# Rework of the Q/K split across GpSimd, ScalarE and VectorE, with scores shifted in place in PSUM and a new slot schedule

A Trainium2 kernel in raw Bass, reviewed for correctness before it was run.

## The reference

~~~python
import numpy as np
import jax
import jax.numpy as jnp
def _softmax(x, axis=-1):
    return jax.nn.softmax(x, axis=axis)
def _gelu(x):
    return jax.nn.gelu(x, approximate=True)
def _silu(x):
    return jax.nn.silu(x)
def _sigmoid(x):
    return jax.nn.sigmoid(x)
def _layernorm(x, axis=-1, eps=1e-5):
    m = jnp.mean(x, axis=axis, keepdims=True)
    v = jnp.var(x, axis=axis, keepdims=True)
    return (x - m) / jnp.sqrt(v + eps)
def _scatter_add(tgt, idx, src, axis=0):
    return tgt.at[idx].add(src)
def _segment_sum(src, seg, n):
    return jax.ops.segment_sum(src, seg, n)
kernel_name = 'mk_adj_preln_d1_adj_512_c73bf2'
def setup_inputs(seed: int = 0):
    np.random.seed(seed)
    _w = jnp.asarray
    def _rec_inputs():
        import jax
        import jax.numpy as jnp
        _gk = jax.random.key(seed)
        x = -0.0002928 + 1 * jax.random.normal(jax.random.fold_in(_gk, 1), (16, 1024, 512), jnp.float32)
        _w = (1.0 + jnp.arange(1024, dtype=jnp.float32)) ** -0.5
        _w = _w / _w.mean()
        _pij = jnp.clip(0.0078125 * _w[:, None] * _w[None, :], 0.0, 1.0)
        _a = jax.random.uniform(jax.random.fold_in(_gk, 2), (1024, 1024)) < _pij
        _a = jnp.logical_or(_a, jnp.eye(1024, dtype=bool))
        _af = _a.astype(jnp.float32)
        adj = _af
        return x, adj
    x, adj = _rec_inputs()
    def _L0_gnn_setup():
        import jax, jax.numpy as jnp
        import numpy as np
        B, N, D = (4, 2048, 512)
        H, HD = (8, 64)
        key = jax.random.key(seed)
        ks = jax.random.split(key, 6)
        x = jax.random.normal(ks[0], (B, N, D), dtype=jnp.float32)
        adj = (jax.random.uniform(ks[1], (N, N)) < 0.1).astype(jnp.float32)
        adj = jnp.maximum(adj, jnp.eye(N, dtype=jnp.float32))
        s = 0.02
        Wq = jax.random.normal(ks[2], (D, H * HD), dtype=jnp.float32) * s
        Wk = jax.random.normal(ks[3], (D, H * HD), dtype=jnp.float32) * s
        Wv = jax.random.normal(ks[4], (D, H * HD), dtype=jnp.float32) * s
        bq = jnp.zeros((H * HD,), dtype=jnp.float32)
        bk = jnp.zeros((H * HD,), dtype=jnp.float32)
        bv = jnp.zeros((H * HD,), dtype=jnp.float32)
        return {'x': x, 'adj': adj, 'Wq': Wq, 'bq': bq, 'Wk': Wk, 'bk': bk, 'Wv': Wv, 'bv': bv}
    _L0_gnn_all = _L0_gnn_setup()
    _L0_gnn_in = {k: v for k, v in _L0_gnn_all.items() if k in ('Wq', 'bq', 'Wk', 'bk', 'Wv', 'bv', )}
    del _L0_gnn_all
    return {
        "x": x,
        "adj": adj,
        "L0_gnn_Wq": _L0_gnn_in["Wq"],
        "L0_gnn_bq": _L0_gnn_in["bq"],
        "L0_gnn_Wk": _L0_gnn_in["Wk"],
        "L0_gnn_bk": _L0_gnn_in["bk"],
        "L0_gnn_Wv": _L0_gnn_in["Wv"],
        "L0_gnn_bv": _L0_gnn_in["bv"],
    }
def reference(x, adj, L0_gnn_Wq, L0_gnn_bq, L0_gnn_Wk, L0_gnn_bk, L0_gnn_Wv, L0_gnn_bv):
    import jax
    import jax.numpy as jnp
    def _L0_gnn_ref(x, adj, Wq, bq, Wk, bk, Wv, bv):
        import jax, jax.numpy as jnp
        import numpy as np
        B, N, D = (4, 2048, 512)
        H, HD = (8, 64)
        b, n, _ = x.shape
        q = (x @ Wq + bq).reshape(b, n, H, HD)
        k = (x @ Wk + bk).reshape(b, n, H, HD)
        v = (x @ Wv + bv).reshape(b, n, H, HD)
        scores = jnp.einsum('bihd,bjhd->bhij', q, k) / jnp.sqrt(jnp.float32(HD))
        mask = jnp.where(adj == 0, jnp.float32(-1000000000.0), jnp.float32(0.0))
        scores = scores + mask[None, None, :, :]
        weights = jax.nn.softmax(scores, axis=-1)
        out = jnp.einsum('bhij,bjhd->bihd', weights, v)
        return out.reshape(b, n, H * HD)
    h = jnp.maximum(_layernorm(x, axis=-1), 0.0)
    x = x + _L0_gnn_ref(h, adj, L0_gnn_Wq, L0_gnn_bq, L0_gnn_Wk, L0_gnn_bk, L0_gnn_Wv, L0_gnn_bv)
    return x
_drawn_inputs = setup_inputs
def setup_inputs(seed=0):
    import zlib
    import numpy as np
    out = dict(_drawn_inputs(seed))
    spreads = {'L0_gnn_bq': (0.0, 0.8), 'L0_gnn_bk': (0.0, 0.8), 'L0_gnn_bv': (0.0, 0.1)}
    factors = {'L0_gnn_Wq': 7.476, 'L0_gnn_Wk': 6.99}
    for name, (base, spread) in spreads.items():
        noise = np.random.default_rng([zlib.crc32(name.encode()), seed]).standard_normal(out[name].shape)
        drawn = base * np.exp(spread * noise) if base else spread * noise
        out[name] = jnp.asarray(drawn.astype(out[name].dtype))
    for name, factor in factors.items():
        out[name] = (out[name] * factor).astype(out[name].dtype)
    return out
~~~

## The kernel before

This version passed the check below.

~~~python
from contextlib import ExitStack
import numpy as np
import concourse.bass as bass
from concourse import mybir
F32 = mybir.dt.float32
F32R = mybir.dt.float32r
BF16 = mybir.dt.bfloat16
ALU = mybir.AluOpType
ACT = mybir.ActivationFunctionType
AX = mybir.AxisListType
P = 128
B, N, D, H = 16, 1024, 512, 8
HD = D // H
C = D // P
NB = N // P
PAIRS = H // 2
GROUPS = 2 * H
GB = NB // 2
UNITS = GROUPS * NB
SBLOCKS = H * NB
SCALE = float(HD) ** -0.5
EPS = 1e-5
MASKED = 1.0e9
HALF = N // 2
RING = 8
LEAD = 5
LAG = 2
QK_AT = {32 * p + s: (p, k) for p in range(PAIRS) for k, s in enumerate((5, 7, 13, 15))}
HT_SLOTS = (80, 84, 86, 88, 92, 94, 96, 100)
HT_AT = {s: t for t, s in enumerate(HT_SLOTS)}
STATS_AT = {s - 4: t for t, s in enumerate(HT_SLOTS)}
V_FROM = UNITS - 6
V_AT = {V_FROM + j: (1, j) for j in range(6)} | {0: (0, 6), 1: (0, 7)}
V_SPLIT_AT = {s + 1: v for s, v in V_AT.items() if s + 1 < UNITS} | {0: (0, 5)}
XLN = 3
XLN_USES = [len(range(r, NB, XLN)) for r in range(XLN)]
def some(n):
    return not (isinstance(n, int) and n <= 0)
def adj_preln_kernel(nc, x, adj, Wq, bq, Wk, bk, Wv, bv, out):
    with ExitStack() as ctx:
        def sb(name, shape, dt=F32):
            return ctx.enter_context(nc.sbuf_tensor(name, shape, dt))
        def sem(name):
            return ctx.enter_context(nc.semaphore(name))
        wqk_dram = nc.dram_tensor("wqk_split", [PAIRS, P, 2 * C * 2 * P], F32, kind="Internal").ap()
        probs = sb("probs", [P, RING, N])
        mask = sb("mask", [P, NB, N], BF16)
        hT = sb("hT", [P, 2, C, N], F32R)
        vs = sb("vs", [P, NB, H, 2 * HD], F32R)
        qA = sb("qA", [P, N], F32R)
        k1A = sb("k1A", [P, N], F32R)
        k2A = sb("k2A", [P, N], F32R)
        qB = sb("qB", [P, 2, N], F32R)
        k1B = sb("k1B", [P, 2, N], F32R)
        k2B = sb("k2B", [P, 2, N], F32R)
        wv = sb("wv", [P, 2, C, D], F32R)
        wqk = sb("wqk", [P, 2, C, 2, P], F32R)
        pT = sb("pT", [P, 2, 2, GB * P], F32R)
        oT = sb("oT", [P, GB * P])
        xres = sb("xres", [P, 2, NB, P])
        xln = sb("xln", [P, XLN, D])
        proj = sb("proj", [P, HALF])
        vb = sb("vb", [P, D])
        bv_all = sb("bv_all", [P, D])
        bqk = sb("bqk", [P, 2, PAIRS])
        ident = sb("ident", [P, P])
        y = sb("y", [P, 2, GB, HD])
        negmax = sb("negmax", [P, RING])
        rowsum = sb("rowsum", [P, 2 * RING])
        rinv = sb("rinv", [P, 2, GB])
        bn = sb("bn", [P, XLN, nc.vector.BN_STATS_DIM])
        mv = sb("mv", [P, XLN, 2])
        rstd = sb("rstd", [P, XLN])
        negmean = sb("negmean", [P, XLN])
        minus_half = sb("minus_half", [P, 1])
        stage = probs[:, 0:6, :].rearrange("p a n -> p (a n)").rearrange(
            "p (w c n) -> p w c n", w=3, c=C)
        wqk_stage = vs[:, :, :, :].rearrange("p a h d -> p (a h d)").rearrange(
            "p (r w c l n) -> p r w c l n", r=PAIRS, w=2, c=C, l=2)
        S = ctx.enter_context(nc.psum_tensor("S", [P, 2, N], F32))
        T = ctx.enter_context(nc.psum_tensor("T", [P, 2, GB * P], F32))
        O = ctx.enter_context(nc.psum_tensor("O", [P, GB * P], F32))
        misc = ctx.enter_context(nc.psum_tensor("misc", [P, D], F32))
        w_in, adj_in, b_in = sem("w_in"), sem("adj_in"), sem("b_in")
        wv_split, wqk_split, wqk_stored = sem("wv_split"), sem("wqk_split"), sem("wqk_stored")
        w_hi, w_used = sem("w_hi"), sem("w_used")
        mask_made, mask_zero, consts, ident_zero = sem("mask_made"), sem("mask_zero"), sem("consts"), sem("ident_zero")
        bias_made = sem("bias_made")
        wqk_in = sem("wqk_in")
        xln_in = [sem(f"xln_in{r}") for r in range(XLN)]
        xres_in = [sem(f"xres_in{r}") for r in range(2)]
        stored = [sem(f"stored{r}") for r in range(2)]
        bn_done, mv_done, ln_part, ln_done = sem("bn_done"), sem("mv_done"), sem("ln_part"), sem("ln_done")
        h_turned, h_hi, h_lo = sem("h_turned"), sem("h_hi"), sem("h_lo")
        qk_mm, qk_evac, qk_ready = sem("qk_mm"), sem("qk_evac"), sem("qk_ready")
        v_mm, v_biased, v_hi, v_ready = sem("v_mm"), sem("v_biased"), sem("v_hi"), sem("v_ready")
        scored, shifted, exped = sem("scored"), sem("shifted"), sem("exped")
        turned, p_hi, p_lo, contracted = sem("turned"), sem("p_hi"), sem("p_lo"), sem("contracted")
        o_copied, o_turned, y_summed, y_scaled, y_added = (
            sem("o_copied"), sem("o_turned"), sem("y_summed"), sem("y_scaled"), sem("y_added"))
        dve_passed, gp_passed, sp_passed = sem("dve_passed"), sem("gp_passed"), sem("sp_passed")
        block = ctx.enter_context(nc.Block())
        def qk_buffers(pair, second):
            if not second:
                return qA[:, :], k1A[:, :], k2A[:, :]
            r = pair % 2
            return qB[:, r, :], k1B[:, r, :], k2B[:, r, :]
        def before(b, slot, is_y, last):
            uses = []
            for s in range(slot + 1):
                if s % NB == LAG:
                    uses.append((s, True, y_summed, GROUPS * b + s // NB))
                if s in V_AT and not (last and s >= V_FROM):
                    nxt, j = V_AT[s]
                    uses.append((s, False, v_biased, NB * (b + nxt) + j + 1))
                if s in QK_AT and not (last and QK_AT[s][0] == PAIRS - 1):
                    p, k = QK_AT[s]
                    uses.append((s, False, qk_evac, 4 * (PAIRS * b + p + 1) + k + 1))
                if s in HT_AT and not last:
                    uses.append((s, False, h_lo, NB * (b + 1) + HT_AT[s] + 1))
            at = [n for n, use in enumerate(uses) if use[:2] == (slot, is_y)][0]
            if at == 0:
                return v_biased, NB * b + 6
            return uses[at - 1][2:]
        @block.sync
        def _(sp):
            def load_xln(b, t):
                sp.sem_inc(sp_passed)
                sp.dma_start(xln[:, t % XLN, :], x[b, t * P:(t + 1) * P, :]).then_inc(xln_in[t % XLN], 16)
            def load_xres(b, p):
                sp.sem_inc(sp_passed)
                src = x[b].rearrange("(i t) c -> t i c", t=P)[:, :, p * P:(p + 1) * P]
                sp.dma_start(xres[:, p % 2], src).then_inc(xres_in[p % 2], 16)
            def load_wqk(p):
                sp.dma_start(wqk[:].rearrange("p w c l n -> p (w c l n)").bitcast(F32),
                             wqk_dram[p]).then_inc(wqk_in, 16)
            def store(b, p):
                sp.sem_inc(sp_passed)
                dst = out[b].rearrange("(i t) c -> t i c", t=P)[:, :, p * P:(p + 1) * P]
                sp.dma_start(dst, xres[:, p % 2]).then_inc(stored[p % 2], 16)
            for t in range(XLN):
                sp.dma_start(xln[:, t, :], x[0, t * P:(t + 1) * P, :]).then_inc(xln_in[t], 16)
            for w, src in enumerate((Wq, Wk, Wv)):
                sp.dma_start(stage[:, w], src.rearrange("(c p) n -> p c n", p=P)).then_inc(w_in, 16)
            for w, src in enumerate((bq, bk)):
                sp.dma_start(bqk[:, w, :], src.rearrange("(r p) -> p r", p=P),
                             allow_slow_non_contiguous=True).then_inc(b_in, 16)
            sp.dma_start(bv_all[:], bv.partition_broadcast(P)).then_inc(b_in, 16)
            sp.wait_ge(wqk_split, 4)
            sp.dma_start(wqk_dram.rearrange("r p n -> p r n"),
                         wqk_stage.rearrange("p r w c l n -> p r (w c l n)").bitcast(F32)).then_inc(wqk_stored, 16)
            sp.wait_ge(w_used, 1)
            sp.dma_start(probs[:, :, :], adj.rearrange("(i p) n -> p i n", p=P)).then_inc(adj_in, 16)
            sp.wait_ge(wqk_stored, 16)
            load_wqk(0)
            for t in range(XLN, NB):
                sp.wait_ge(h_turned, t - XLN + 1)
                load_xln(0, t)
            for p in range(2):
                load_xres(0, p)
            sp.wait_ge(qk_mm, 4)
            load_wqk(1)
            def body(b, first=False, last=False):
                for p in range(PAIRS):
                    if not (first and p == 0):
                        sp.wait_ge(y_added, 4 * (PAIRS * b + p))
                        if p == 0:
                            store(b - 1, PAIRS - 1)
                        else:
                            store(b, p - 1)
                        if not (last and p == PAIRS - 1):
                            r = (p + 1) % 2
                            sp.wait_ge(stored[r], 16 * (2 * b + (p + 1) // 2))
                            if p == PAIRS - 1:
                                load_xres(b + 1, 0)
                            else:
                                load_xres(b, p + 1)
                    if not (last and p >= PAIRS - 2):
                        sp.wait_ge(qk_mm, 4 * (PAIRS * b + p + 1) + 4)
                        load_wqk((p + 2) % PAIRS)
                    if last:
                        continue
                    if p == 1:
                        sp.wait_ge(h_turned, NB * (b + 1))
                        for t in range(XLN):
                            load_xln(b + 1, t)
                    if p == 2:
                        for t in range(XLN, NB):
                            sp.wait_ge(h_turned, NB * (b + 1) + t - XLN + 1)
                            load_xln(b + 1, t)
            body(0, first=True)
            with sp.Fori(1, B - 1) as b:
                body(b)
            body(B - 1, last=True)
            sp.wait_ge(y_added, GROUPS * B)
            store(B - 1, PAIRS - 1)
            for r in range(2):
                sp.wait_ge(stored[r], 16 * B * PAIRS // 2)
        @block.gpsimd
        def _(gp):
            gp.memset(ident[:], 0.0).then_inc(ident_zero, 1)
            gp.memset(minus_half[:], -0.5).then_inc(ident_zero, 1)
            gp.wait_ge(ident_zero, 2)
            gp.affine_select(out=ident[:], in_=ident[:], compare_op=ALU.not_equal, fill=1.0, base=0,
                             pattern=[[-1, P]], channel_multiplier=1).then_inc(consts, 1)
            def normalise(b, t):
                r, n = t % XLN, NB * b + t
                gp.wait_ge(mv_done, n + 1)
                gp.sem_inc(gp_passed)
                gp.tensor_scalar(rstd[:, r:r + 1], mv[:, r, 1:2], EPS, None, ALU.add).then_inc(ln_part, 1)
                gp.tensor_scalar(negmean[:, r:r + 1], mv[:, r, 0:1], -1.0, None, ALU.mult).then_inc(ln_part, 1)
                gp.wait_ge(ln_part, 3 * n + 2)
                gp.tensor_tensor(rstd[:, r:r + 1], rstd[:, r:r + 1], minus_half[:], ALU.pow).then_inc(ln_part, 1)
                gp.wait_ge(ln_part, 3 * n + 3)
                gp.sem_inc(gp_passed)
                gp.tensor_scalar(xln[:, r, :], xln[:, r, :], negmean[:, r:r + 1], rstd[:, r:r + 1],
                                 ALU.add, ALU.mult).then_inc(ln_done, 1)
            def split_v(b, j):
                gp.wait_ge(v_hi, NB * b + j + 1)
                v3 = vs[:, j, :, :].bitcast(F32)
                gp.tensor_tensor(vs[:, j, :, HD:], vb[:].rearrange("p (h d) -> p h d", h=H),
                                 v3[:, :, :HD], ALU.subtract).then_inc(v_ready, 1)
            def finish(b, g):
                n, r, p = GROUPS * b + g, g % 2, (g // 4) % 2
                gp.wait_ge(y_summed, n + 1)
                gp.tensor_tensor(y[:, r], y[:, r], rinv[:, r, :].unsqueeze(2).to_broadcast([P, GB, HD]),
                                 ALU.mult).then_inc(y_scaled, 1)
                gp.wait_ge(y_scaled, n + 1)
                if g % 4 == 0:
                    gp.wait_ge(xres_in[p], 16 * (2 * b + (g // 8) + 1))
                cols = HD * ((g // 2) % 2)
                dst = xres[:, p, GB * (g % 2):GB * (g % 2) + GB, cols:cols + HD]
                gp.tensor_tensor(dst, dst, y[:, r], ALU.add).then_inc(y_added, 1)
            for t in range(NB):
                normalise(0, t)
            for j in range(5):
                split_v(0, j)
            def body(b, first=False, last=False):
                for u in range(UNITS):
                    if u in STATS_AT and not last:
                        normalise(b + 1, STATS_AT[u])
                    if u in V_SPLIT_AT and not (last and u > V_FROM):
                        nxt, j = V_SPLIT_AT[u]
                        split_v(b + nxt, j)
                    if u % NB == LAG and not (first and u == LAG):
                        if u == LAG:
                            finish(b - 1, GROUPS - 1)
                        else:
                            finish(b, u // NB - 1)
            body(0, first=True)
            with gp.Fori(1, B - 1) as b:
                body(b)
            body(B - 1, last=True)
            finish(B - 1, GROUPS - 1)
        @block.tensor
        def _(pe):
            def turn_h(b, t, free=None):
                pe.wait_ge(ln_done, NB * b + t + 1)
                if free:
                    pe.wait_ge(*free)
                for c in range(C):
                    mm = pe.transpose(misc[:, c * P:(c + 1) * P], xln[:, t % XLN, c * P:(c + 1) * P], ident[:])
                mm.then_inc(h_turned, 1)
            def project_qk(b, p, k, free):
                w, half = k % 2, k // 2
                pair = PAIRS * b + p
                cols = slice(half * HALF, (half + 1) * HALF)
                pe.wait_ge(h_lo, NB * (b + p // PAIRS) + GB * (half + 1))
                pe.wait_ge(wqk_in, 16 * (pair + 1))
                pe.wait_ge(*free)
                parts = [(c, wl, hl) for c in range(C) for wl, hl in ((0, 0), (0, 1), (1, 0))]
                for n, (c, wl, hl) in enumerate(parts):
                    mm = pe.matmul(misc[:], wqk[:, w, c, wl, :], hT[:, hl, c, cols],
                                   start=n == 0, stop=n == len(parts) - 1)
                mm.then_inc(qk_mm, 1)
            def project_v(b, j, free):
                pe.wait_ge(h_lo, NB * (b + 1))
                pe.wait_ge(*free)
                if isinstance(b, int) and b == 0:
                    pe.wait_ge(wv_split, 1)
                parts = [(c, wl, hl) for c in range(C) for wl, hl in ((0, 0), (1, 0), (0, 1))]
                for n, (c, wl, hl) in enumerate(parts):
                    mm = pe.matmul(misc[:], hT[:, hl, c, j * P:(j + 1) * P], wv[:, wl, c, :],
                                   start=n == 0, stop=n == len(parts) - 1)
                mm.then_inc(v_mm, 1)
            def score(b, s):
                n = SBLOCKS * b + s
                q, k1, k2 = qk_buffers(s // 16, (s // 8) % 2)
                i = s % NB
                pe.wait_ge(qk_ready, 4 * (PAIRS * b + s // 16 + 1))
                if some(n - 1):
                    pe.wait_ge(shifted, n - 1)
                for half in range(2):
                    cols = slice(half * HALF, (half + 1) * HALF)
                    dst = S[:, s % 2, cols]
                    pe.matmul(dst, q[:, i * P:(i + 1) * P], k1[:, cols], start=True, stop=False)
                    mm = pe.matmul(dst, q[:, i * P:(i + 1) * P], k2[:, cols], start=False, stop=True)
                mm.then_inc(scored, 1)
            def turn_probs(b, u):
                n, g, j = UNITS * b + u, u // NB, u % NB
                if j == 0:
                    pe.wait_ge(exped, GB * (GROUPS * b + g + 1))
                if some(n - 1):
                    pe.wait_ge(p_lo, n - 1)
                for i in range(GB):
                    mm = pe.transpose(T[:, u % 2, i * P:(i + 1) * P],
                                      probs[:, (GB * g + i) % RING, j * P:(j + 1) * P], ident[:])
                mm.then_inc(turned, 1)
            def contract(b, u):
                n, g, j, head = UNITS * b + u, u // NB, u % NB, u // (2 * NB)
                if g == 0:
                    pe.wait_ge(v_ready, NB * b + j + 1)
                if j == 0 and some(GROUPS * b + g):
                    pe.wait_ge(o_copied, GROUPS * b + g)
                pe.wait_ge(p_lo, n + 1)
                for part in range(2):
                    mm = pe.matmul(O[:], vs[:, j, head, :], pT[:, u % 2, part, :],
                                   start=(j == 0 and part == 0), stop=(j == NB - 1 and part == 1))
                mm.then_inc(contracted, 1)
            def turn_out(b, g, free):
                pe.wait_ge(o_copied, GROUPS * b + g + 1)
                pe.wait_ge(*free)
                for i in range(GB):
                    mm = pe.transpose(misc[:, i * P:(i + 1) * P], oT[:, i * P:(i + 1) * P], ident[:])
                mm.then_inc(o_turned, 1)
            pe.wait_ge(consts, 1)
            for t in range(NB):
                turn_h(0, t, (h_lo, t) if t else None)
            for k in range(4):
                project_qk(0, 0, k, (qk_evac, k) if k else (h_lo, NB))
            for s in range(LEAD):
                score(0, s)
            for j in range(6):
                project_v(0, j, (v_biased, j) if j else (qk_evac, 4))
            def body(b, first=False, last=False):
                for u in range(UNITS):
                    if u < LAG:
                        if not first:
                            contract(b - 1, UNITS - LAG + u)
                    else:
                        contract(b, u - LAG)
                    if u == LAG and not first:
                        turn_out(b - 1, GROUPS - 1, before(b, u, True, last))
                    if u > LAG and u % NB == LAG:
                        turn_out(b, u // NB - 1, before(b, u, True, last))
                    turn_probs(b, u)
                    s = (u + 9) // 2
                    if u % 2 and s < SBLOCKS:
                        score(b, s)
                    if u % 2 and s >= SBLOCKS and not last:
                        score(b + 1, s - SBLOCKS)
                    if u in V_AT and not (last and u >= V_FROM):
                        nxt, j = V_AT[u]
                        project_v(b + nxt, j, before(b, u, False, last))
                    if u in QK_AT and not (last and QK_AT[u][0] == PAIRS - 1):
                        p, k = QK_AT[u]
                        project_qk(b, p + 1, k, before(b, u, False, last))
                    if u in HT_AT and not last:
                        turn_h(b + 1, HT_AT[u], before(b, u, False, last))
            body(0, first=True)
            with pe.Fori(1, B - 1) as b:
                body(b)
            body(B - 1, last=True)
            for u in range(UNITS - LAG, UNITS):
                contract(B - 1, u)
            turn_out(B - 1, GROUPS - 1, (y_summed, GROUPS * B - 1))
        @block.scalar
        def _(act):
            def copy_out(b, g):
                n = GROUPS * b + g
                act.wait_ge(contracted, NB * (n + 1))
                if some(n):
                    act.wait_ge(o_turned, n)
                act.copy(oT[:], O[:]).then_inc(o_copied, 1)
            def probs_hi(b, u):
                n = UNITS * b + u
                act.wait_ge(turned, n + 1)
                if some(n - 1):
                    act.wait_ge(contracted, n - 1)
                act.copy(pT[:, u % 2, 0, :], T[:, u % 2, :]).then_inc(p_hi, 1)
            def exponential(b, s):
                n = SBLOCKS * b + s
                act.wait_ge(shifted, n + 1)
                row = probs[:, s % RING, :]
                act.activation(row, row, ACT.Exp, bias=negmax[:, s % RING:s % RING + 1], scale=-1.0,
                               accum_out=rowsum[:, s % (2 * RING):s % (2 * RING) + 1]).then_inc(exped, 1)
            def evacuate_qk(b, p, k):
                w, half, pair = k % 2, k // 2, PAIRS * b + p
                act.wait_ge(qk_mm, 4 * pair + k + 1)
                if some(4 * pair + k):
                    act.wait_ge(qk_ready, 4 * pair + k)
                scale = -SCALE if w == 0 else 1.0
                cols = slice(half * HALF, (half + 1) * HALF)
                pb = p % PAIRS
                act.activation(proj[:], misc[:], ACT.Identity, bias=bqk[:, w, pb:pb + 1], scale=scale)
                q_, k1_, _ = qk_buffers(p, 0)
                q2_, k12_, _ = qk_buffers(p, 1)
                if w == 0:
                    moves = [(0, q_, 0), (HD, q2_, HD)]
                else:
                    moves = [(0, k1_, 0), (0, k1_, HD), (HD, k12_, HD), (HD, k12_, 0)]
                for src, dst, at in moves:
                    last = act.activation(dst[at:at + HD, cols], misc[src:src + HD, :], ACT.Identity,
                                          bias=bqk[src:src + HD, w, pb:pb + 1], scale=scale)
                last.then_inc(qk_evac, 1)
            def h_high(b, t):
                act.wait_ge(h_turned, NB * b + t + 1)
                act.activation(hT[:, 0, :, t * P:(t + 1) * P], misc[:].rearrange("p (c n) -> p c n", c=C),
                               ACT.Relu).then_inc(h_hi, 1)
            def v_high(b, j):
                act.wait_ge(v_biased, NB * b + j + 1)
                act.copy(vs[:, j, :, :HD], vb[:].rearrange("p (h d) -> p h d", h=H)).then_inc(v_hi, 1)
            act.wait_ge(bias_made, 1)
            for t in range(NB):
                h_high(0, t)
            for k in range(4):
                evacuate_qk(0, 0, k)
            for s in range(LEAD - 1):
                exponential(0, s)
            act.wait_ge(wqk_stored, 16)
            for j in range(5):
                v_high(0, j)
            def body(b, first=False, last=False):
                for u in range(UNITS):
                    if u == 1 and not first:
                        copy_out(b - 1, GROUPS - 1)
                    if u > 1 and u % NB == 1:
                        copy_out(b, u // NB - 1)
                    probs_hi(b, u)
                    s = u // 2 + LEAD - 1
                    if u % 2 == 0 and s < SBLOCKS:
                        exponential(b, s)
                    if u % 2 == 0 and s >= SBLOCKS and not last:
                        exponential(b + 1, s - SBLOCKS)
                    if u in V_SPLIT_AT and not (last and u > V_FROM):
                        nxt, j = V_SPLIT_AT[u]
                        v_high(b + nxt, j)
                    if u in QK_AT and not (last and QK_AT[u][0] == PAIRS - 1):
                        evacuate_qk(b, QK_AT[u][0] + 1, QK_AT[u][1])
                    if u in HT_AT and not last:
                        h_high(b + 1, HT_AT[u])
            body(0, first=True)
            with act.Fori(1, B - 1) as b:
                body(b)
            body(B - 1, last=True)
            copy_out(B - 1, GROUPS - 1)
        @block.vector
        def _(dve):
            def stats(b, t):
                r, n = t % XLN, NB * b + t
                dve.wait_ge(xln_in[r], 16 * (XLN_USES[r] * b + t // XLN + 1))
                if some(n - XLN + 1):
                    dve.wait_ge(ln_done, n - XLN + 1)
                dve.bn_stats(bn[:, r, :], xln[:, r, :]).then_inc(bn_done, 1)
                dve.wait_ge(bn_done, n + 1)
                dve.sem_inc(dve_passed)
                dve.bn_aggr(mv[:, r, :], bn[:, r, :]).then_inc(mv_done, 1)
            def h_low(b, t):
                dve.wait_ge(h_hi, NB * b + t + 1)
                cols = slice(t * P, (t + 1) * P)
                dve.scalar_tensor_tensor(hT[:, 1, :, cols], misc[:].rearrange("p (c n) -> p c n", c=C), 0.0,
                                         hT[:, 0, :, cols].bitcast(F32), ALU.max, ALU.subtract).then_inc(h_lo, 1)
            def split_qk(b, p, k):
                w, half = k % 2, k // 2
                dve.wait_ge(qk_evac, 4 * (PAIRS * b + p) + k + 1)
                cols = slice(half * HALF, (half + 1) * HALF)
                q_, k1_, k2_ = qk_buffers(p, 0)
                q2_, k12_, k22_ = qk_buffers(p, 1)
                if w == 0:
                    moves = [(0, q_, q_, HD), (HD, q2_, q2_, 0)]
                else:
                    moves = [(0, k1_, k2_, 0), (0, k1_, k2_, HD), (HD, k12_, k22_, HD), (HD, k12_, k22_, 0)]
                for src, hi, lo, at in moves:
                    last = dve.tensor_tensor(lo[at:at + HD, cols], proj[src:src + HD, :],
                                             hi[src:src + HD, cols].bitcast(F32), ALU.subtract)
                last.then_inc(qk_ready, 1)
            def bias_v(b, j):
                n = NB * b + j
                dve.wait_ge(v_mm, n + 1)
                if some(n):
                    dve.wait_ge(v_ready, n)
                dve.tensor_tensor(vb[:], misc[:], bv_all[:], ALU.add).then_inc(v_biased, 1)
            def shift(b, s):
                n = SBLOCKS * b + s
                dve.wait_ge(scored, n + 1)
                free = NB * (GROUPS * b + s // GB - 1)
                if some(free):
                    dve.wait_ge(turned, free)
                dve.sem_inc(dve_passed)
                dve.tensor_tensor_reduce(probs[:, s % RING, :], S[:, s % 2, :], mask[:, s % NB, :], 1.0,
                                         3.0e38, ALU.add, ALU.min,
                                         negmax[:, s % RING:s % RING + 1]).then_inc(shifted, 1)
            def probs_low(b, u):
                dve.wait_ge(p_hi, UNITS * b + u + 1)
                dve.tensor_tensor(pT[:, u % 2, 1, :], T[:, u % 2, :], pT[:, u % 2, 0, :].bitcast(F32),
                                  ALU.subtract).then_inc(p_lo, 1)
            def sum_parts(b, g):
                n, r = GROUPS * b + g, g % 2
                if some(n - 1):
                    dve.wait_ge(y_added, n - 1)
                dve.wait_ge(exped, GB * (n + 1))
                at = GB * g % (2 * RING)
                dve.reciprocal(rinv[:, r, :], rowsum[:, at:at + GB])
                dve.wait_ge(o_turned, n + 1)
                dve.tensor_reduce(y[:, r], misc[:].rearrange("p (i l d) -> p i d l", i=GB, l=2),
                                  AX.X, ALU.add).then_inc(y_summed, 1)
            dve.wait_ge(b_in, 48)
            dve.tensor_scalar(bqk[:, 0, :], bqk[:, 0, :], -SCALE, None, ALU.mult).then_inc(bias_made, 1)
            dve.wait_ge(w_in, 48)
            for w in range(2):
                src = stage[:, w].rearrange("p c (r n) -> p c r n", r=PAIRS)
                for r in range(PAIRS):
                    hi = dve.tensor_copy(wqk_stage[:, r, w, :, 0, :], src[:, :, r, :])
                hi.then_inc(w_hi, 1)
            dve.tensor_copy(wv[:, 0], stage[:, 2]).then_inc(w_hi, 1)
            dve.wait_ge(w_hi, 3)
            for w in range(2):
                src = stage[:, w].rearrange("p c (r n) -> p c r n", r=PAIRS)
                for r in range(PAIRS):
                    lo = dve.tensor_tensor(wqk_stage[:, r, w, :, 1, :], src[:, :, r, :],
                                           wqk_stage[:, r, w, :, 0, :].bitcast(F32), ALU.subtract)
                lo.then_inc(wqk_split, 2)
            dve.tensor_tensor(wv[:, 1], stage[:, 2], wv[:, 0].bitcast(F32), ALU.subtract).then_inc(wv_split, 1)
            dve.wait_ge(wv_split, 1)
            dve.sem_inc(w_used, 1)
            for t in range(NB):
                stats(0, t)
                if t >= 1:
                    h_low(0, t - 1)
            h_low(0, NB - 1)
            dve.wait_ge(adj_in, 16)
            for i in range(NB):
                last = dve.tensor_scalar(mask[:, i, :], probs[:, i, :], 0.0, MASKED, ALU.is_equal, ALU.mult)
            last.then_inc(mask_made, 1)
            dve.wait_ge(mask_made, 1)
            for k in range(4):
                split_qk(0, 0, k)
            for s in range(LEAD):
                shift(0, s)
            for j in range(6):
                bias_v(0, j)
            def body(b, first=False, last=False):
                for u in range(UNITS):
                    if u == LAG and not first:
                        sum_parts(b - 1, GROUPS - 1)
                    if u > LAG and u % NB == LAG:
                        sum_parts(b, u // NB - 1)
                    probs_low(b, u)
                    s = (u + 9) // 2
                    if u % 2 and s < SBLOCKS:
                        shift(b, s)
                    if u % 2 and s >= SBLOCKS and not last:
                        shift(b + 1, s - SBLOCKS)
                    if u in V_AT and not (last and u >= V_FROM):
                        nxt, j = V_AT[u]
                        bias_v(b + nxt, j)
                    if u - 1 in QK_AT and not (last and QK_AT[u - 1][0] == PAIRS - 1):
                        split_qk(b, QK_AT[u - 1][0] + 1, QK_AT[u - 1][1])
                    if u - 1 in HT_AT and not last:
                        h_low(b + 1, HT_AT[u - 1])
                    if u in STATS_AT and not last:
                        stats(b + 1, STATS_AT[u])
            body(0, first=True)
            with dve.Fori(1, B - 1) as b:
                body(b)
            body(B - 1, last=True)
            sum_parts(B - 1, GROUPS - 1)
_INS = ["x", "adj", "L0_gnn_Wq", "L0_gnn_bq", "L0_gnn_Wk", "L0_gnn_bk", "L0_gnn_Wv", "L0_gnn_bv"]
def kernel(**inputs):
    import concourse.bacc as bacc
    from concourse.bass_utils import run_bass_kernel_spmd
    nc = bacc.Bacc("TRN2", target_bir_lowering=False, num_devices=1)
    arrays, args = {}, []
    for name in _INS:
        a = np.ascontiguousarray(inputs[name])
        arrays[f"in_{name}"] = a
        args.append(nc.dram_tensor(f"in_{name}", a.shape, mybir.dt.from_np(a.dtype), kind="ExternalInput").ap())
    args.append(nc.dram_tensor("out_0", (B, N, D), F32, kind="ExternalOutput").ap())
    adj_preln_kernel(nc, *args)
    r = run_bass_kernel_spmd(nc, [arrays], core_ids=[0])
    return r.results[0]["out_0"]
~~~

## The change

The change spreads the evacuation of Q and K projections over three engines. ScalarE evacuates `misc` once into `proj`, GpSimd makes the high parts and the same-partition low part of K, ScalarE doubles K across partitions, and VectorE makes the cross-partition low parts. The masked, negated scores now stay in PSUM: `shift` rewrites `S` in place and `exponential` reads `S` and writes `probs`. The slots for Q/K, transposes of h and scores are moved to fit the new distances between engines.

~~~diff
--- before.py
+++ after.py
@@ -24,10 +24,10 @@
 HALF = N // 2
 RING = 8
 LEAD = 5
 LAG = 2
-QK_AT = {32 * p + s: (p, k) for p in range(PAIRS) for k, s in enumerate((5, 7, 13, 15))}
-HT_SLOTS = (80, 84, 86, 88, 92, 94, 96, 100)
+QK_AT = {32 * p + s: (p, k) for p in range(PAIRS) for k, s in enumerate((5, 9, 13, 17))}
+HT_SLOTS = (83, 86, 89, 93, 96, 99, 103, 107)
 HT_AT = {s: t for t, s in enumerate(HT_SLOTS)}
 STATS_AT = {s - 4: t for t, s in enumerate(HT_SLOTS)}
 V_FROM = UNITS - 6
 V_AT = {V_FROM + j: (1, j) for j in range(6)} | {0: (0, 6), 1: (0, 7)}
@@ -92,8 +92,9 @@
         stored = [sem(f"stored{r}") for r in range(2)]
         bn_done, mv_done, ln_part, ln_done = sem("bn_done"), sem("mv_done"), sem("ln_part"), sem("ln_done")
         h_turned, h_hi, h_lo = sem("h_turned"), sem("h_hi"), sem("h_lo")
         qk_mm, qk_evac, qk_ready = sem("qk_mm"), sem("qk_evac"), sem("qk_ready")
+        qk_high, qk_natural, k_doubled = sem("qk_high"), sem("qk_natural"), sem("k_doubled")
         v_mm, v_biased, v_hi, v_ready = sem("v_mm"), sem("v_biased"), sem("v_hi"), sem("v_ready")
         scored, shifted, exped = sem("scored"), sem("shifted"), sem("exped")
         turned, p_hi, p_lo, contracted = sem("turned"), sem("p_hi"), sem("p_lo"), sem("contracted")
         o_copied, o_turned, y_summed, y_scaled, y_added = (
@@ -219,8 +220,25 @@
                 gp.wait_ge(v_hi, NB * b + j + 1)
                 v3 = vs[:, j, :, :].bitcast(F32)
                 gp.tensor_tensor(vs[:, j, :, HD:], vb[:].rearrange("p (h d) -> p h d", h=H),
                                  v3[:, :, :HD], ALU.subtract).then_inc(v_ready, 1)
+            def split_qk(b, p, k):
+                n = 4 * (PAIRS * b + p) + k
+                cols = slice(k // 2 * HALF, (k // 2 + 1) * HALF)
+                gp.wait_ge(qk_evac, n + 1)
+                for second in range(2):
+                    q, k1, _ = qk_buffers(p, second)
+                    rows = slice(HD * second, HD * second + HD)
+                    done = gp.tensor_copy((k1 if k % 2 else q)[rows, cols], proj[rows, :])
+                    done.then_inc(qk_high, 1)
+                if k % 2:
+                    gp.wait_ge(qk_high, 2 * n + 2)
+                    for second in range(2):
+                        _, k1, k2 = qk_buffers(p, second)
+                        rows = slice(HD * second, HD * second + HD)
+                        done = gp.tensor_tensor(k2[rows, cols], proj[rows, :], k1[rows, cols].bitcast(F32),
+                                                ALU.subtract)
+                    done.then_inc(qk_natural, 2)
             def finish(b, g):
                 n, r, p = GROUPS * b + g, g % 2, (g // 4) % 2
                 gp.wait_ge(y_summed, n + 1)
                 gp.tensor_tensor(y[:, r], y[:, r], rinv[:, r, :].unsqueeze(2).to_broadcast([P, GB, HD]),
@@ -232,8 +250,10 @@
                 dst = xres[:, p, GB * (g % 2):GB * (g % 2) + GB, cols:cols + HD]
                 gp.tensor_tensor(dst, dst, y[:, r], ALU.add).then_inc(y_added, 1)
             for t in range(NB):
                 normalise(0, t)
+            for k in range(4):
+                split_qk(0, 0, k)
             for j in range(5):
                 split_v(0, j)
             def body(b, first=False, last=False):
                 for u in range(UNITS):
@@ -241,8 +261,10 @@
                         normalise(b + 1, STATS_AT[u])
                     if u in V_SPLIT_AT and not (last and u > V_FROM):
                         nxt, j = V_SPLIT_AT[u]
                         split_v(b + nxt, j)
+                    if u in QK_AT and not (last and QK_AT[u][0] == PAIRS - 1):
+                        split_qk(b, QK_AT[u][0] + 1, QK_AT[u][1])
                     if u % NB == LAG and not (first and u == LAG):
                         if u == LAG:
                             finish(b - 1, GROUPS - 1)
                         else:
@@ -288,9 +310,9 @@
                 q, k1, k2 = qk_buffers(s // 16, (s // 8) % 2)
                 i = s % NB
                 pe.wait_ge(qk_ready, 4 * (PAIRS * b + s // 16 + 1))
                 if some(n - 1):
-                    pe.wait_ge(shifted, n - 1)
+                    pe.wait_ge(exped, n - 1)
                 for half in range(2):
                     cols = slice(half * HALF, (half + 1) * HALF)
                     dst = S[:, s % 2, cols]
                     pe.matmul(dst, q[:, i * P:(i + 1) * P], k1[:, cols], start=True, stop=False)
@@ -343,12 +365,12 @@
                         turn_out(b - 1, GROUPS - 1, before(b, u, True, last))
                     if u > LAG and u % NB == LAG:
                         turn_out(b, u // NB - 1, before(b, u, True, last))
                     turn_probs(b, u)
-                    s = (u + 9) // 2
-                    if u % 2 and s < SBLOCKS:
+                    s = u // 2 + LEAD
+                    if u % 2 == 0 and s < SBLOCKS:
                         score(b, s)
-                    if u % 2 and s >= SBLOCKS and not last:
+                    if u % 2 == 0 and s >= SBLOCKS and not last:
                         score(b + 1, s - SBLOCKS)
                     if u in V_AT and not (last and u >= V_FROM):
                         nxt, j = V_AT[u]
                         project_v(b + nxt, j, before(b, u, False, last))
@@ -379,31 +401,30 @@
                     act.wait_ge(contracted, n - 1)
                 act.copy(pT[:, u % 2, 0, :], T[:, u % 2, :]).then_inc(p_hi, 1)
             def exponential(b, s):
                 n = SBLOCKS * b + s
+                free = NB * (GROUPS * b + s // GB - 1)
+                if some(free):
+                    act.wait_ge(turned, free)
                 act.wait_ge(shifted, n + 1)
-                row = probs[:, s % RING, :]
-                act.activation(row, row, ACT.Exp, bias=negmax[:, s % RING:s % RING + 1], scale=-1.0,
+                act.activation(probs[:, s % RING, :], S[:, s % 2, :], ACT.Exp,
+                               bias=negmax[:, s % RING:s % RING + 1], scale=-1.0,
                                accum_out=rowsum[:, s % (2 * RING):s % (2 * RING) + 1]).then_inc(exped, 1)
             def evacuate_qk(b, p, k):
-                w, half, pair = k % 2, k // 2, PAIRS * b + p
+                w, pair = k % 2, PAIRS * b + p
                 act.wait_ge(qk_mm, 4 * pair + k + 1)
                 if some(4 * pair + k):
                     act.wait_ge(qk_ready, 4 * pair + k)
-                scale = -SCALE if w == 0 else 1.0
-                cols = slice(half * HALF, (half + 1) * HALF)
-                pb = p % PAIRS
-                act.activation(proj[:], misc[:], ACT.Identity, bias=bqk[:, w, pb:pb + 1], scale=scale)
-                q_, k1_, _ = qk_buffers(p, 0)
-                q2_, k12_, _ = qk_buffers(p, 1)
-                if w == 0:
-                    moves = [(0, q_, 0), (HD, q2_, HD)]
-                else:
-                    moves = [(0, k1_, 0), (0, k1_, HD), (HD, k12_, HD), (HD, k12_, 0)]
-                for src, dst, at in moves:
-                    last = act.activation(dst[at:at + HD, cols], misc[src:src + HD, :], ACT.Identity,
-                                          bias=bqk[src:src + HD, w, pb:pb + 1], scale=scale)
-                last.then_inc(qk_evac, 1)
+                    act.wait_ge(qk_natural, 4 * pair + k)
+                act.activation(proj[:], misc[:], ACT.Identity, bias=bqk[:, w, p % PAIRS:p % PAIRS + 1],
+                               scale=-SCALE if w == 0 else 1.0).then_inc(qk_evac, 1)
+            def double_k(b, p, k, second):
+                cols = slice(k // 2 * HALF, (k // 2 + 1) * HALF)
+                _, k1, _ = qk_buffers(p, second)
+                at = HD if second else 0
+                if not second:
+                    act.wait_ge(qk_evac, 4 * (PAIRS * b + p) + k + 1)
+                act.copy(k1[HD - at:2 * HD - at, cols], proj[at:at + HD, :]).then_inc(k_doubled, 1)
             def h_high(b, t):
                 act.wait_ge(h_turned, NB * b + t + 1)
                 act.activation(hT[:, 0, :, t * P:(t + 1) * P], misc[:].rearrange("p (c n) -> p c n", c=C),
                                ACT.Relu).then_inc(h_hi, 1)
@@ -414,8 +435,11 @@
             for t in range(NB):
                 h_high(0, t)
             for k in range(4):
                 evacuate_qk(0, 0, k)
+                if k % 2:
+                    double_k(0, 0, k, 0)
+                    double_k(0, 0, k, 1)
             for s in range(LEAD - 1):
                 exponential(0, s)
             act.wait_ge(wqk_stored, 16)
             for j in range(5):
@@ -436,8 +460,12 @@
                         nxt, j = V_SPLIT_AT[u]
                         v_high(b + nxt, j)
                     if u in QK_AT and not (last and QK_AT[u][0] == PAIRS - 1):
                         evacuate_qk(b, QK_AT[u][0] + 1, QK_AT[u][1])
+                    for second in range(2):
+                        v = u - 2 - second
+                        if v in QK_AT and QK_AT[v][1] % 2 and not (last and QK_AT[v][0] == PAIRS - 1):
+                            double_k(b, QK_AT[v][0] + 1, QK_AT[v][1], second)
                     if u in HT_AT and not last:
                         h_high(b + 1, HT_AT[u])
             body(0, first=True)
             with act.Fori(1, B - 1) as b:
@@ -459,22 +487,22 @@
                 dve.wait_ge(h_hi, NB * b + t + 1)
                 cols = slice(t * P, (t + 1) * P)
                 dve.scalar_tensor_tensor(hT[:, 1, :, cols], misc[:].rearrange("p (c n) -> p c n", c=C), 0.0,
                                          hT[:, 0, :, cols].bitcast(F32), ALU.max, ALU.subtract).then_inc(h_lo, 1)
-            def split_qk(b, p, k):
-                w, half = k % 2, k // 2
-                dve.wait_ge(qk_evac, 4 * (PAIRS * b + p) + k + 1)
-                cols = slice(half * HALF, (half + 1) * HALF)
-                q_, k1_, k2_ = qk_buffers(p, 0)
-                q2_, k12_, k22_ = qk_buffers(p, 1)
-                if w == 0:
-                    moves = [(0, q_, q_, HD), (HD, q2_, q2_, 0)]
-                else:
-                    moves = [(0, k1_, k2_, 0), (0, k1_, k2_, HD), (HD, k12_, k22_, HD), (HD, k12_, k22_, 0)]
-                for src, hi, lo, at in moves:
-                    last = dve.tensor_tensor(lo[at:at + HD, cols], proj[src:src + HD, :],
-                                             hi[src:src + HD, cols].bitcast(F32), ALU.subtract)
-                last.then_inc(qk_ready, 1)
+            def low_across(b, p, k, second):
+                n = 4 * (PAIRS * b + p) + k
+                cols = slice(k // 2 * HALF, (k // 2 + 1) * HALF)
+                q, k1, k2 = qk_buffers(p, second)
+                hi, lo = (k1, k2) if k % 2 else (q, q)
+                at = HD if second else 0
+                dve.wait_ge(qk_high, 2 * n + 1 + second)
+                if second and k % 2:
+                    dve.wait_ge(k_doubled, n + 1)
+                    dve.wait_ge(qk_natural, n + 1)
+                done = dve.tensor_tensor(lo[HD - at:2 * HD - at, cols], proj[at:at + HD, :],
+                                         hi[at:at + HD, cols].bitcast(F32), ALU.subtract)
+                if second:
+                    done.then_inc(qk_ready, 1)
             def bias_v(b, j):
                 n = NB * b + j
                 dve.wait_ge(v_mm, n + 1)
                 if some(n):
@@ -482,13 +510,10 @@
                 dve.tensor_tensor(vb[:], misc[:], bv_all[:], ALU.add).then_inc(v_biased, 1)
             def shift(b, s):
                 n = SBLOCKS * b + s
                 dve.wait_ge(scored, n + 1)
-                free = NB * (GROUPS * b + s // GB - 1)
-                if some(free):
-                    dve.wait_ge(turned, free)
                 dve.sem_inc(dve_passed)
-                dve.tensor_tensor_reduce(probs[:, s % RING, :], S[:, s % 2, :], mask[:, s % NB, :], 1.0,
+                dve.tensor_tensor_reduce(S[:, s % 2, :], S[:, s % 2, :], mask[:, s % NB, :], 1.0,
                                          3.0e38, ALU.add, ALU.min,
                                          negmax[:, s % RING:s % RING + 1]).then_inc(shifted, 1)
             def probs_low(b, u):
                 dve.wait_ge(p_hi, UNITS * b + u + 1)
@@ -533,9 +558,10 @@
                 last = dve.tensor_scalar(mask[:, i, :], probs[:, i, :], 0.0, MASKED, ALU.is_equal, ALU.mult)
             last.then_inc(mask_made, 1)
             dve.wait_ge(mask_made, 1)
             for k in range(4):
-                split_qk(0, 0, k)
+                low_across(0, 0, k, 0)
+                low_across(0, 0, k, 1)
             for s in range(LEAD):
                 shift(0, s)
             for j in range(6):
                 bias_v(0, j)
@@ -545,18 +571,20 @@
                         sum_parts(b - 1, GROUPS - 1)
                     if u > LAG and u % NB == LAG:
                         sum_parts(b, u // NB - 1)
                     probs_low(b, u)
-                    s = (u + 9) // 2
-                    if u % 2 and s < SBLOCKS:
+                    s = u // 2 + LEAD
+                    if u % 2 == 0 and s < SBLOCKS:
                         shift(b, s)
-                    if u % 2 and s >= SBLOCKS and not last:
+                    if u % 2 == 0 and s >= SBLOCKS and not last:
                         shift(b + 1, s - SBLOCKS)
                     if u in V_AT and not (last and u >= V_FROM):
                         nxt, j = V_AT[u]
                         bias_v(b + nxt, j)
-                    if u - 1 in QK_AT and not (last and QK_AT[u - 1][0] == PAIRS - 1):
-                        split_qk(b, QK_AT[u - 1][0] + 1, QK_AT[u - 1][1])
+                    for second in range(2):
+                        v = u - 2 - second
+                        if v in QK_AT and not (last and QK_AT[v][0] == PAIRS - 1):
+                            low_across(b, QK_AT[v][0] + 1, QK_AT[v][1], second)
                     if u - 1 in HT_AT and not last:
                         h_low(b + 1, HT_AT[u - 1])
                     if u in STATS_AT and not last:
                         stats(b + 1, STATS_AT[u])
~~~

## The check

The check is the build for the chip, then a run in the instruction-level simulator with its race detector on. The run must end, and the outputs must be finite and agree with the reference within bounds. The ways it can end:

A. it passes
B. a data race: two accesses to the same memory (SBUF, PSUM or DRAM) that nothing orders, a PSUM bank conflict among them
C. a semaphore race: a wait that different increments can meet, or an increment or clear that is not ordered with a wait and can change what the wait sees
D. deadlock or hang: instructions wait on each other for ever, whether the build finds the cycle, the simulator stops, or the run times out
E. NaN or inf turns up in an output or on the way
F. wrong values: finite, but they differ from the reference by more than the check allows
G. a read of memory that was never written or still holds another tile's data, or an access out of bounds
H. the build refuses the kernel: no space, an operand or instruction that the hardware rules do not allow, or a check of the builder such as low-precision accumulation
I. the chip stops the program with an error

## The review, before the run

**Least trusted place: `qk_natural` in `evacuate_qk`.** `proj` is a single buffer, so ScalarE must know that all its readers are done before overwriting it. The code waits `act.wait_ge(qk_ready, 4 * pair + k)` and then `act.wait_ge(qk_natural, 4 * pair + k)`.

The only increment of `qk_natural` is `done.then_inc(qk_natural, 2)` in `split_qk`, and it sits under `if k % 2:`. The semaphore therefore takes only these values within a pair:
- after k=0: 4·pair
- after k=1: 4·pair + 2
- after k=2: 4·pair + 2
- after k=3: 4·pair + 4

The waits ask for 4·pair, +1, +2 and +3 before k = 0, 1, 2, 3. The even ones are met. The odd ones are not, since before k=1 the value is 4·pair against a demand of 4·pair + 1.

Prologue, pair 0:
- `evacuate_qk(0, 0, 0)` skips both waits and raises `qk_evac` to 1.
- GpSimd runs `split_qk(0, 0, 0)`: two copies, `qk_high` = 2, `qk_natural` still 0. It then waits for `qk_evac` ≥ 2.
- VectorE runs both `low_across(0, 0, 0, ·)`, so `qk_ready` = 1. It then waits for `qk_high` ≥ 3.
- ScalarE, in `evacuate_qk(0, 0, 1)`, passes `qk_ready` ≥ 1 and stops at `qk_natural` ≥ 1.
- PE finishes `project_qk` k=1 and waits for `qk_evac` ≥ 2 before k=2. SP waits for `qk_mm` ≥ 4.

The increment ScalarE needs comes from `split_qk(0, 0, 1)`, which waits on `qk_evac` ≥ 2, and that comes from the very activation ScalarE is holding back. The cycle has two engines and no other incrementer, so nothing breaks it.

**Whether anything fails before that point.**
- `qA`/`qB` in k=0: GpSimd writes rows 0–63 and 64–127 respectively. VectorE writes the opposite halves and reads the high parts after `dve.wait_ge(qk_high, 2 * n + 1 + second)`. Ordered and disjoint.
- `misc`: only ScalarE reads a Q/K projection now, and `qk_evac` releases it.
- Build: GpSimd touches only SBUF. An F32R output from GpSimd was already accepted in `split_v`. `low_across` takes both inputs from the same start partition. The in-place `shift` has one PSUM input and writes fp32 to PSUM.

**Checked and sound apart from the stall.**
- `S` reuse: `score` waits `exped` ≥ n−1, so the exponential of block s−2 is finished.
- `probs` ring: `exponential` waits `turned` ≥ NB·(GROUPS·b + s//GB − 1). That covers the group two back, the last user of the slot.
- Score schedule: `score` at even u takes s = u//2 + 5 and needs exp s−2, issued at u−2.
- `misc` order: the QK slots (69, 73, 77, 81, 101, …) and HT slots (83 to 107) do not collide with each other or with V slots. `before` still lists uses in PE program order.
- hT reuse: the last projection from the old batch is at u=81 and the first h transpose at 83.
- New-batch h: `project_qk` at 101 needs four blocks (last `h_low` at 94). At 109 it needs eight (last at 108).
- `qk_ready`: the last `low_across` for a pair is at 32p+20 and the first score needing it at 32p+22.
- `qA` reuse: pair p's last score from it is at 32p+4, before the projection at 32p+5.
- `k_doubled`: two per odd k, so `n + 1` is met at k=1 (2) and k=3 (4). The `qk_natural` wait in `low_across` is consistent too, because it occurs only at odd k.
- Numerics: high and low parts come from the same fp32 `proj`.

Chances: A 2%, B 1%, C 1%, D 94%, E 0%, F 0%, G 0%, H 2%, I 0%.

Forecast: D

## The result

The version deadlocked.

~~~text
DeadlockException: Deadlock detected!
simulate(): machine quiescent with 45 timeline(s) still parked — deadlock:
  core 0 I-10540: parked on SemWait { wait: SyncWait { sync_type: semaphore, id: 131, ant_name: Some("qk_high"), wait_mode: sem_ge_imm, wait_value: Some(3), wait_reg: None }, receive_overhead_ns: 7 }
  core 0 I-10543: parked on DeviceAcquire { device: Engine { engine: DVE, component: WAIT_STAGE }, role: OTHER, parts: DeviceParts { mask: 65535, mode: 0 } }
  core 0 I-1325: parked on DeviceAcquire { device: Engine { engine: PE, component: WAIT_STAGE }, role: OTHER, parts: DeviceParts { mask: 65535, mode: 0 } }
  core 0 I-1325: parked on SemWait { wait: SyncWait { sync_type: semaphore, id: 129, ant_name: Some("qk_evac"), wait_mode: sem_ge_imm, wait_value: Some(2), wait_reg: None }, receive_overhead_ns: 29 }
  core 0 I-1326: parked on DeviceAcquire { device: Engine { engine: PE, component: WAIT_STAGE }, role: OTHER, parts: DeviceParts { mask: 65535, mode: 0 } }
  core 0 I-1327: parked on DeviceAcquire { device: Engine { engine: PE, component: WAIT_STAGE }, role: OTHER, parts: DeviceParts { mask: 65535, mode: 0 } }
  core 0 I-1328: parked on DeviceAcquire { device: Engine { engine: PE, component: WAIT_STAGE }, role: OTHER, parts: DeviceParts { mask: 65535, mode: 0 } }
  core 0 I-1329: parked on DeviceAcquire { device: Engine { engine: PE, component: WAIT_STAGE }, role: OTHER, parts: DeviceParts { mask: 65535, mode: 0 } }
  core 0 I-1330: parked on DeviceAcquire { device: Engine { engine: PE, component: WAIT_STAGE }, role: OTHER, parts: DeviceParts { mask: 65535, mode: 0 } }
  core 0 I-1331: parked on DeviceAcquire { device: Engine { engine: PE, component: WAIT_STAGE }, role: OTHER, parts: DeviceParts { mask: 65535, mode: 0 } }
  core 0 I-1332: parked on DeviceAcquire { device: Engine { engine: PE, component: WAIT_STAGE }, role: OTHER, parts: DeviceParts { mask: 65535, mode: 0 } }
  core 0 I-421: parked on SemWait { wait: SyncWait { sync_type: semaphore, id: 129, ant_name: Some("qk_evac"), wait_mode: sem_ge_imm, wait_value: Some(2), wait_reg: None }, receive_overhead_ns: 35 }
  core 0 I-422: parked on DeviceAcquire { device: Engine { engine: Pool, component: WAIT_STAGE }, role
~~~

## The repair

A later version passed the same check. Against the failing version:

~~~diff
--- before.py
+++ after.py
@@ -26,7 +26,7 @@
 LEAD = 5
 LAG = 2
 QK_AT = {32 * p + s: (p, k) for p in range(PAIRS) for k, s in enumerate((5, 9, 13, 17))}
-HT_SLOTS = (83, 86, 89, 93, 96, 99, 103, 107)
+HT_SLOTS = (83, 86, 88, 92, 96, 99, 103, 107)
 HT_AT = {s: t for t, s in enumerate(HT_SLOTS)}
 STATS_AT = {s - 4: t for t, s in enumerate(HT_SLOTS)}
 V_FROM = UNITS - 6
@@ -225,19 +225,22 @@
                 n = 4 * (PAIRS * b + p) + k
                 cols = slice(k // 2 * HALF, (k // 2 + 1) * HALF)
                 gp.wait_ge(qk_evac, n + 1)
+                gp.sem_inc(gp_passed)
                 for second in range(2):
                     q, k1, _ = qk_buffers(p, second)
                     rows = slice(HD * second, HD * second + HD)
-                    done = gp.tensor_copy((k1 if k % 2 else q)[rows, cols], proj[rows, :])
-                    done.then_inc(qk_high, 1)
+                    gp.tensor_copy((k1 if k % 2 else q)[rows, cols], proj[rows, :]).then_inc(qk_high, 1)
+                    gp.wait_ge(qk_high, 2 * n + 1 + second)
+                    if not (k % 2 and second):
+                        gp.sem_inc(gp_passed)
                 if k % 2:
-                    gp.wait_ge(qk_high, 2 * n + 2)
                     for second in range(2):
                         _, k1, k2 = qk_buffers(p, second)
                         rows = slice(HD * second, HD * second + HD)
-                        done = gp.tensor_tensor(k2[rows, cols], proj[rows, :], k1[rows, cols].bitcast(F32),
-                                                ALU.subtract)
-                    done.then_inc(qk_natural, 2)
+                        gp.tensor_tensor(k2[rows, cols], proj[rows, :], k1[rows, cols].bitcast(F32),
+                                         ALU.subtract).then_inc(qk_natural, 1)
+                        gp.wait_ge(qk_natural, n + second)
+                gp.sem_inc(gp_passed)
             def finish(b, g):
                 n, r, p = GROUPS * b + g, g % 2, (g // 4) % 2
                 gp.wait_ge(y_summed, n + 1)
@@ -414,6 +417,7 @@
                 act.wait_ge(qk_mm, 4 * pair + k + 1)
                 if some(4 * pair + k):
                     act.wait_ge(qk_ready, 4 * pair + k)
+                if k % 2 == 0 and some(4 * pair + k):
                     act.wait_ge(qk_natural, 4 * pair + k)
                 act.activation(proj[:], misc[:], ACT.Identity, bias=bqk[:, w, p % PAIRS:p % PAIRS + 1],
                                scale=-SCALE if w == 0 else 1.0).then_inc(qk_evac, 1)
~~~

## Which parts matter

Each of these was run through the same check:

- the repair without its part at lines 228 to 228 (from `for second in range(2):`) of the failing version: passed the check
- only the part of the repair at lines 417 to 417 (from `act.wait_ge(qk_natural, 4 * pair + k)`) of the failing version: failed with a data race ("RaceCondition: Serialization hazard (Pool instruction with Q7 core 4 reading SBUF partitions 64-79 then Pool instruction with Q7 core 0 reading SBUF partitions 64-79): the earlier instruction is Pool instruction #60 and engine Pool is only synchronized with Pool instructions through #59 when the current instruction issues; two Q7 cores both reading, or both writing, the same 16 SBUF partitions at the same time can corrupt data and hang the Pool engine (seen on trn2 hardware). Make the Pool engine wait for the earlier instruction's completion before it is")
- the repair without its part at lines 231 to 234 (from `done = gp.tensor_copy((k1 if k % 2 else q)[rows, cols], proj[rows, :])`) of the failing version: failed with a data race ("RaceCondition: Serialization hazard (Pool instruction with Q7 core 4 reading SBUF partitions 64-79 then Pool instruction with Q7 core 0 reading SBUF partitions 64-79): the earlier instruction is Pool instruction #60 and engine Pool is only synchronized with Pool instructions through #59 when the current instruction issues; two Q7 cores both reading, or both writing, the same 16 SBUF partitions at the same time can corrupt data and hang the Pool engine (seen on trn2 hardware). Make the Pool engine wait for the earlier instruction's completion before it is")
- the repair without its part at lines 238 to 240 (from `done = gp.tensor_tensor(k2[rows, cols], proj[rows, :], k1[rows, cols].`) of the failing version: failed with a data race ("RaceCondition: Serialization hazard (Pool instruction with Q7 core 0 reading SBUF partitions 64-79 then Pool instruction with Q7 core 4 reading SBUF partitions 64-79): the earlier instruction is Pool instruction #66 and engine Pool is only synchronized with Pool instructions through #64 when the current instruction issues; two Q7 cores both reading, or both writing, the same 16 SBUF partitions at the same time can corrupt data and hang the Pool engine (seen on trn2 hardware). Make the Pool engine wait for the earlier instruction's completion before it is")
- only the part of the repair at lines 29 to 29 (from `HT_SLOTS = (83, 86, 89, 93, 96, 99, 103, 107)`) of the failing version: deadlocked, as before
- only the part of the repair at lines 228 to 228 (from `for second in range(2):`) of the failing version: deadlocked, as before

## Why

**The fault.** `evacuate_qk` demands `act.wait_ge(qk_natural, 4 * pair + k)` before every k except the first. The only increment, `done.then_inc(qk_natural, 2)` in `split_qk`, stands under `if k % 2:`. The semaphore therefore takes only even values: within a pair it is 4·pair before k=0 and k=1, 4·pair + 2 after k=1, and 4·pair + 4 after k=3. The demand before an odd k is one more than anything already issued can supply.

**Order of events in the prologue (b=0, p=0).**
- ScalarE runs `evacuate_qk(0, 0, 0)`, so `qk_evac` is 1. Next in its code is `evacuate_qk(0, 0, 1)`, whose waits precede the activation that would make `qk_evac` 2.
- GpSimd runs `split_qk(0, 0, 0)`: two copies, `qk_high` is 2, `qk_natural` stays 0. Next is `split_qk(0, 0, 1)`, which opens with `gp.wait_ge(qk_evac, n + 1)`, that is 2. The `qk_natural` increment comes after that wait.

So ScalarE waits for `qk_natural` ≥ 1, which GpSimd would raise later, and GpSimd waits for `qk_evac` ≥ 2, which ScalarE would raise later.

**The message.** `qk_high` with wait value 3 is `2 * n + 1 + second` for n=1, second=0: VectorE in `low_across(0, 0, 1, 0)`. One `qk_evac` wait of 2 is PE before `project_qk` k=2. The other, I-421, is followed by a parked Pool instruction and fits the head of `split_qk(0, 0, 1)`. The printed text is cut before any line on `qk_natural`; that link rests on the code.

**What cures it.** `if k % 2 == 0 and some(4 * pair + k):` drops the impossible wait for odd k. Nothing is lost. At even k GpSimd's only reads of `proj` are the two copies. The second `low_across` waits for `qk_high` ≥ 2n + 2 before raising `qk_ready`, so `qk_ready` already covers both copies. This is a cure, not a silencing: the run with only this part reports a data race instead of the deadlock, and the whole repair passes.

**A second fault behind the first.** That same run then fails with a data race among Pool instructions: core 4 and core 0 both reading partitions 64-79, with no wait by which Pool knows the earlier one to be complete. `split_qk` brought in Pool instructions on `rows = slice(HD * second, HD * second + HD)`, which for second=1 starts at partition 64, beside full-height ones such as the subtraction of `split_v`. The prologue copies are ordered behind `normalise`, because the `qk_evac` they wait for descends from `ln_done` through PE, ScalarE and VectorE. At slot 5, where `split_qk(0, 1, 0)` runs, the waits passed so far cover seven of the eight `v_ready` increments: `bias_v(0, 7)` asks for 7, and `contract` at that slot for 4. A likely pair is therefore the subtraction of `split_v(0, 7)` and the copy at partition 64, but the message names no line.

Two parts cure this fault:
- the new wait after each copy, `gp.wait_ge(qk_high, 2 * n + 1 + second)`;
- the new wait after each subtraction, `gp.wait_ge(qk_natural, n + second)`, with single increments.

Leaving out either one brings a Pool race back. Each part also holds a change of `gp_passed` increments. The runs do not separate those from the waits, though the message asks for a wait.

**What has nothing to do with it.** `gp.sem_inc(gp_passed)` before the copies is not needed: the repair passes without it. Alone, it still deadlocks. The new `HT_SLOTS` alone also deadlocks, so it does not touch this fault. The repair without it was not run, so whether the check needs it is not settled.

## On a chip

The code alone shows that the wait cycle would hang a chip too, since no instruction outside the cycle raises either semaphore; the Trainium skill, "Debugging Trainium Hangs", names unsatisfiable semaphore waits as a cause of kernel hangs. The Pool hazard behind it is described by the tool's own message as able to corrupt data and hang the Pool engine, "seen on trn2 hardware"; no chip run of this kernel is shown.

## The review in hindsight

The forecast and cause were right. The deciding step was to list the values `qk_natural` can hold within a pair and set them beside the waits for k = 0 to 3, then to show that the missing increment lies behind a `qk_evac` that ScalarE itself withholds. The predicted parked waits, `qk_high` ≥ 3 on VectorE and `qk_evac` ≥ 2 on PE and GpSimd, match the message.

The runs show one real flaw. "Checked and sound apart from the stall" was too wide. For the `qA`/`qB` writes the review compared GpSimd with VectorE and wrote "Ordered and disjoint". It did not compare GpSimd's instructions with their own predecessors. With only the deadlock cured, the kernel fails on a race between Pool instructions.

The code offered the sign: at slot 5 `split_qk` starts a copy at partition 64 after the full-height `split_v(0, 7)` of slot 2, whose `v_ready` no wait passed by then covers, and at slot 9 it ends with subtractions that Pool does not wait for before the full-height `finish` of slot 10. The Trainium skill, "GPSIMD Engine Reference", says that consecutive Pool instructions are not a barrier between Q7 cores, though its example is a read after a write rather than two reads.

## What to carry to other kernels

When an increment moves under a condition, write out the value after each trip beside every wait; here the increment of 2 lay behind the odd-numbered wait that needed it. A deadlock hides what lies behind it, so go on reviewing past the stall.
